# A change to a kernel

A Trainium2 kernel in raw Bass. Each change is traced through the code before it is run; then its result is given, and at the end why.

## The inputs

From the reference program:

~~~python
kernel_name = 'mk_prb_d1_jaxref_r4_37ef63'
_drawn_inputs = setup_inputs
def setup_inputs(seed: int=0):
    np.random.seed(seed)
    _w = jnp.asarray
    def _L0_attn_setup():
        import jax, jax.numpy as jnp
        import numpy as np
        B, S, E, H = (4, 1024, 256, 16)
        D = E // H
        def _xavier(key, out_f, in_f):
            lim = float(np.sqrt(6.0 / (in_f + out_f)))
            return jax.random.uniform(key, (out_f, in_f), jnp.float32, -lim, lim)
        def _feature_map(t):
            return jax.nn.elu(t) + 1.0
        key = jax.random.key(seed)
        ks = jax.random.split(key, 9)
        x = jax.random.normal(ks[0], (B, S, E), jnp.float32)
        Wq = _xavier(ks[1], E, E)
        Wk = _xavier(ks[2], E, E)
        Wv = _xavier(ks[3], E, E)
        Wo = _xavier(ks[4], E, E)
        bq = jnp.zeros((E,), jnp.float32)
        bk = jnp.zeros((E,), jnp.float32)
        bv = jnp.zeros((E,), jnp.float32)
        bo = jnp.zeros((E,), jnp.float32)
        return {'x': x, 'Wq': Wq, 'bq': bq, 'Wk': Wk, 'bk': bk, 'Wv': Wv, 'bv': bv, 'Wo': Wo, 'bo': bo}
    _L0_attn_in = _L0_attn_setup()
    def _L0_ffn_setup():
        import jax, jax.numpy as jnp
        import numpy as np
        N, T, D = (4, 1024, 256)
        NUM_EXPERTS = 8
        EXPERT_CAP = 2.0
        MLP_RATIO = 4
        HIDDEN = MLP_RATIO * D
        key = jax.random.key(seed)
        k1, k2, k3, k4 = jax.random.split(key, 4)
        x = jax.random.normal(k1, (N, T, D), dtype=jnp.float32)
        gate_w = jax.random.truncated_normal(k2, -2.0, 2.0, (D, NUM_EXPERTS), dtype=jnp.float32) * 0.02
        w1 = jax.random.normal(k3, (NUM_EXPERTS, D, HIDDEN), dtype=jnp.float32) * 0.02
        w2 = jax.random.normal(k4, (NUM_EXPERTS, HIDDEN, D), dtype=jnp.float32) * 0.02
        return {'x': x, 'gate_w': gate_w, 'w1': w1, 'w2': w2}
    _L0_ffn_in = _L0_ffn_setup()
    _d = {'L0_attn_x': _L0_attn_in['x'], 'L0_attn_Wq': _L0_attn_in['Wq'], 'L0_attn_bq': _L0_attn_in['bq'], 'L0_attn_Wk': _L0_attn_in['Wk'], 'L0_attn_bk': _L0_attn_in['bk'], 'L0_attn_Wv': _L0_attn_in['Wv'], 'L0_attn_bv': _L0_attn_in['bv'], 'L0_attn_Wo': _L0_attn_in['Wo'], 'L0_attn_bo': _L0_attn_in['bo'], 'L0_ffn_gate_w': _L0_ffn_in['gate_w'], 'L0_ffn_w1': _L0_ffn_in['w1'], 'L0_ffn_w2': _L0_ffn_in['w2']}
    _x0 = _d['L0_attn_x']
    _d['L0_attn_x'] = jax.random.normal(jax.random.fold_in(jax.random.key(seed), 1), (16, 1024, 256), dtype=_x0.dtype)
    del _x0
    return _d
def setup_inputs(seed=0):
    import zlib
    import numpy as np
    out = dict(_drawn_inputs(seed))
    spreads = {'L0_attn_bq': (0.0, 0.8),
     'L0_attn_bk': (0.0, 0.8),
     'L0_attn_bv': (0.0, 0.1),
     'L0_attn_bo': (0.0, 0.1)}
    factors = {'L0_attn_Wq': 7.54, 'L0_attn_Wk': 4.179}
    for name, (base, spread) in spreads.items():
        noise = np.random.default_rng([zlib.crc32(name.encode()), seed]).standard_normal(out[name].shape)
        drawn = base * np.exp(spread * noise) if base else spread * noise
        out[name] = jnp.asarray(drawn.astype(out[name].dtype))
    for name, factor in factors.items():
        out[name] = (out[name] * factor).astype(out[name].dtype)
    return out
~~~

## The kernel

This version passes the check below. Parts that the changes do not touch are left out, as marked.

~~~python
from contextlib import ExitStack
import concourse.bass as bass
from concourse import mybir
ALU = mybir.AluOpType
ACT = mybir.ActivationFunctionType
F32 = mybir.dt.float32
F16 = mybir.dt.float16
BF16 = mybir.dt.bfloat16
U32 = mybir.dt.uint32
I32 = mybir.dt.int32
AX = mybir.AxisListType
ds = bass.ds
P = 128
S = 1024
D = 256
E = 8
HID = 1024
CAP = 2 * S // E
HD = 16
NT = S // P
DC = D // P
HC = HID // P
HALF = NT // 2
XSCALE = 2.0 ** 11
EXP_MASK = 0x7F800000
TOP = 8
class Counts:
    def __init__(self):
        self.of = {}
    def add(self, sem, per, step, credit):
        self.of[sem.name] = (per, step, credit)
        return sem
    def at(self, sem, n, k=0):
        per, step, credit = self.of[sem.name]
        return n * (per * step) + (k + 1 + credit) * step
    def credit(self, sem):
        per, step, credit = self.of[sem.name]
        return credit * step
def held(eng, value):
    return value if isinstance(value, int) else eng.to_reg(value)
def block_program(nc, x, Wq, bq, Wk, bk, Wv, bv, Wo, bo, gate_w, w1, w2, out, table, mix, acc):
# ... lines 42 to 44 left out
    XR = 3
# ... lines 46 to 53 left out
    HEADS = D // HD
    QUAD = 32
    x_rows = x.rearrange("n (j p) d -> n p j d", p=P)
# ... lines 57 to 70 left out
    with ExitStack() as whole:
# ... lines 72 to 74 left out
        at, credit = counts.at, counts.credit
        def event(name, per=1, step=1, credit=0):
            return counts.add(sem(name), per, step, credit)
        def sb_in(ctx):
            return lambda name, shape, dt: ctx.enter_context(nc.sbuf_tensor(name, shape, dt))
# ... lines 80 to 86 stand in the diff
        scales = sb("scales", [P, E, 5], F32)
        consts = event("consts")
# ... lines 89 to 94 left out
        anti = sb("anti", [P, P], F32)
# ... lines 96 to 137 left out
        def weight_high(act, load, r, i):
            act.wait_ge(part_in[r], at(part_in[r], load))
            act.wait_ge(cur_done, at(cur_done, load))
            nc.scalar.activation(part_dst(i, 0, r), staged(r), ACT.Copy,
                                 scale=cur[i][:, 2 + r // 2:3 + r // 2]).then_inc(whi_done, 1)
# ... lines 143 to 243 left out
        with ExitStack() as ctx:
            sb, ps = sb_in(ctx), ps_in(ctx)
            xring = sb("xring", [P, XR, NT, D], F32)
            x2ring = sb("x2ring", [P, 2, NT, D], F32)
# ... lines 248 to 256 left out
            minus_half = sb("minus_half", [P, NT], F32)
            xm = sb("xm", [P, HALF, D], F32)
# ... lines 259 to 265 stand in the diff
            wq = sb("wq", [P, 2, DC, D], F16)
            wkv = sb("wkv", [P, 2, DC, 2 * D], F16)
            wg = sb("wg", [P, 2, DC, E], F16)
            woT = sb("woT", [P, DC, D], F32)
            bqT = sb("bqT", [P, DC], F32)
# ... lines 271 to 277 stand in the diff
            winv = sb("winv", [P, 3], F32)
            winv_neg = sb("winv_neg", [P, 3], F32)
            head_mask = sb("head_mask", [P, P], F32)
            ek = sb("ek", [P, 2, D], F32)
            phik = sb("phik", [P, 4, D], F32)
            kv1 = sb("kv1", [P, 4, 2 * DC, P + 1], F32)
            eps = sb("eps", [P, 1], F32)
            bqT_neg = sb("bqT_neg", [P, DC], F32)
            bqT_one = sb("bqT_one", [P, DC], F32)
# ... lines 287 to 295 left out
            ksz = sb("ksz", [P, DC, HEADS + QUAD], F32)
            spread = sb("spread", [P, NT, DC, P], BF16)
# ... lines 298 to 300 left out
            bias_hi = qz[0][:, 0, 0:D].bitcast(F16)
# ... lines 302 to 312 left out
            rowno = sb("rowno", [P, 1], I32)
            rowbit = sb("rowbit", [P, 3, 2], I32)
            rowpart = sb("rowpart", [P, 2, 3], F32)
            pE = ps("pE", [P, 512])
            pP = [ps(f"pP{i}", [P, 512]) for i in range(2)]
            pG = ps("pG", [P, 2, HALF, 64])
            pKV = ps("pKV", [P, 512])
            pQ = ps("pQ", [P, 512])
            pD = ps("pD", [P, 512])
            pO = ps("pO", [P, 512])
            banks_z = {True: [pE, pD, pE, pD], False: [pD, pKV, pD, pKV]}
            banks_o = {True: [pO, pE, pO, pD], False: [pO, pG, pO, pG]}
            banks_mo, banks_kv = {True: pD, False: pP[0]}, {True: pD, False: pP[1]}
# ... lines 326 to 333 stand in the diff
            x2_in = event("x2_in", step=16)
            zero_out = event("zero_out", step=16)
# ... lines 336 to 380 left out
            piece_in = [event(f"piece_in{i}", per=PIECES // 2, step=16) for i in range(2)]
# ... lines 382 to 384 left out
            off_step = event("off_step")
# ... lines 386 to 414 stand in the diff
                        piece = n * (PIECES // 2) + q // 2
                        value = held(sp, at(piece_done[i], n, q // 2 - 1))
                        sp.wait_ge(consts, 1)
                        sp.wait_ge(piece_done[i], value)
                        if i == 0:
                            dst, src = wpiece[:, 0, :], w1_rows[ds(piece * P, P), :]
                        else:
                            dst = wpiece[:, 1, :].rearrange("p (r d) -> p r d", r=4)
                            src = w2_rows[ds(piece * (4 * P), 4 * P), :].rearrange("(r p) d -> p r d", p=P)
                        sp.dma_start(dst, src).then_inc(piece_in[i], 16)
# ... lines 425 to 456 left out
                def body(n, s1, s2, load, load2, scan, nxt):
# ... lines 458 to 492 left out
                    if s1:
                        sp.dma_start(
                            acc_rows[ds(n, 1)].rearrange("o p j d -> p (o j) d"),
                            zeros[:, :].unsqueeze(1).to_broadcast([P, NT, D])).then_inc(zero_out, 16)
# ... lines 497 to 502 left out
                    if s2:
# ... lines 504 to 509 stand in the diff
                        (NB - 2, NB - 1, True, True, False, True, False), (NB - 1, NB, True, True, False, True, False),
                        (NB, NB + LAG - 1, False, True, False, True, False),
                        (NB + LAG - 1, NB + LAG, False, True, False, False, False)]:
                    if hi - lo == 1:
                        if lo == NB - 2:
# ... lines 515 to 528 left out
                for h in range(2):
# ... lines 530 to 532 left out
                    value = held(sp, at(mix_out[h], NB - 1))
                    sp.wait_ge(consts, 1)
                    sp.wait_ge(mix_out[h], value)
# ... lines 536 to 571 stand in the diff
                    pool.wait_ge(aggr_done, value)
                    g.tensor_scalar(veps[:, :], moments[:, :, 1], 1e-5, None, ALU.add).then_inc(veps_done, 1)
                    pool.wait_ge(veps_done, at(veps_done, n))
                    pool.wait_ge(rstd_done, at(rstd_done, n, -1))
                    g.tensor_tensor(rpow[:, :], veps[:, :], minus_half[:, :], ALU.pow).then_inc(rpow_done, 1)
                def centre(n, j):
# ... lines 578 to 580 left out
                        pool.wait_ge(lo_done, at(lo_done, n, j - HALF))
                    g.tensor_scalar(xm[:, j % HALF, :], xring[:, n % XR, j, :], moments[:, j, 0:1], None, ALU.subtract).then_inc(xm_done, 1)
# ... lines 583 to 592 stand in the diff
                    pool.wait_ge(kv_turned, at(kv_turned, m, -1))
                    g.tensor_copy(kvs[:, :, :], kvring[:, ds(m % QR, 1), :, :].rearrange("p o c t -> p (o c) t")).then_inc(kvs_done, 1)
                    value = held(pool, at(kvs_done, m))
                    pool.wait_ge(consts, 1)
                    pool.wait_ge(kvs_done, value)
                    for c in range(DC):
                        g.tensor_tensor(kvm[:, c, :], kvs[:, c, 0:P], head_mask[:, :], ALU.mult).then_inc(kvm_done, 1)
                        first = HEADS + c * (P // HD)
                        g.tensor_scalar(ksz[:, c, first:first + P // HD], head_mask[:, :].rearrange("p (b i) -> p b i", i=HD)[:, :, 0],
                                        kvs[:, c, P:P + 1], None, ALU.mult).then_inc(kvm_done, 1)
                def add_bo(m, u):
                    pool.wait_ge(x2_in, at(x2_in, m))
                    tiles = x2ring[:, ds(m % 2, 1), 2 * u:2 * u + 2, :].rearrange("p o j d -> p (o j) d")
                    g.tensor_tensor(tiles, tiles, bo_all[:, :].unsqueeze(1).to_broadcast([P, 2, D]), ALU.add).then_inc(bo_done, 1)
                for n in range(NB):
# ... lines 608 to 612 left out
                    if n < NB - 1:
# ... lines 614 to 619 stand in the diff
                        pool.wait_ge(sc_step, at(sc_step, 0, 0))
                        g.partition_all_reduce(ewall[:, :, :].rearrange("p a e -> p (a e)"),
                                               ewmax[:, :, :].rearrange("p a e -> p (a e)"), P,
                                               bass.bass_isa.ReduceOp.max).then_inc(sc_fold, 1)
# ... lines 624 to 632 left out
                    add_bo(NB - 1, u)
# ... lines 634 to 647 stand in the diff
                    if jj == 0:
# ... lines 649 to 651 left out
                    a.activation(xhl[h][:, jj, 0, :, :].rearrange("p c t -> p (c t)"), xm[:, j % HALF, :], ACT.Copy,
                                            scale=rstd[:, j:j + 1]).then_inc(hi_done, 1)
                def keys(n, j):
                    act.wait_ge(proj, at(proj, n, j))
                    act.wait_ge(k_done, at(k_done, n, j - 2))
                    a.activation(ek[:, j % 2, :], pP[j % 2][:, 0:D], ACT.Relu, scale=winv_neg[:, 2:3]).then_inc(kneg_done, 1)
                    act.wait_ge(kv_used, at(kv_used, n, j - 4))
                    a.activation(kv1[:, j % 4, :, 0:P], pP[j % 2][:, :].rearrange("p (c t) -> p c t", c=2 * DC),
                                 ACT.Copy, scale=winv[:, 2:3]).then_inc(kv_done, 1)
                    act.wait_ge(kneg_done, at(kneg_done, n, j))
                    a.activation(ek[:, j % 2, :], ek[:, j % 2, :], ACT.Exp, scale=-1.0).then_inc(ek_done, 1)
                def queries(n, u):
# ... lines 664 to 666 left out
                    a.activation(eq[:, u % 2, :], pQ[:, :], ACT.Relu, scale=winv_neg[:, 0:1], bias=bqT_neg[:, c:c + 1]).then_inc(qneg_done, 1)
                    a.activation(qraw[:, u % 2, :], pQ[:, :], ACT.Identity, scale=winv[:, 0:1], bias=bqT_one[:, c:c + 1]).then_inc(qraw_done, 1)
                    act.wait_ge(qneg_done, at(qneg_done, n, u))
                    a.activation(eq[:, u % 2, :], eq[:, u % 2, :], ACT.Exp, scale=-1.0).then_inc(eq_done, 1)
                def gate_exp(n, h):
                    act.wait_ge(gsub_done, at(gsub_done, n, h))
                    a.activation(gexp[:, h, :, :], gsub[:, h, :, :], ACT.Exp, scale=winv[:, 1:2]).then_inc(gexp_done, 1)
                def sums_out(n):
                    act.wait_ge(kv_used, at(kv_used, n, NT - 1))
                    a.activation(kvring[:, n % QR, :, :].rearrange("p c t -> p (c t)"), pKV[:, 0:DC * (P + 1)], ACT.Copy).then_inc(kv_out, 1)
                def shift(m):
                    act.wait_ge(den, at(den, m))
                    a.activation(dd[:, :], pE[:, 0:P], ACT.Identity, bias=eps[:, 0:1]).then_inc(shifted, 1)
                def blocks_out(m, alone=False):
                    act.wait_ge(kv_turned, at(kv_turned, m))
                    a.activation(kvT[:, :, :].rearrange("p c t -> p (c t)"), banks_kv[not alone][:, 0:DC * P], ACT.Copy).then_inc(kvT_done, 1)
# ... lines 683 to 692 stand in the diff
                        if j < HALF:
# ... lines 694 to 730 left out
            def _(dve):
# ... lines 732 to 734 left out
                def stats_of(n, j):
                    if j == 0:
                        dve.wait_ge(x_in, at(x_in, n))
                    last = v.bn_stats(stats[:, j, :], tile_of(n, j))
                    if j == NT - 1:
                        last.then_inc(stat_done, 1)
                def moments_of(n):
                    value = held(dve, at(veps_done, n, -1))
                    dve.wait_ge(consts, 1)
                    dve.wait_ge(veps_done, value)
                    if not (isinstance(n, int) and n == 0):
                        value = held(dve, at(xm_done, n, -1))
                        dve.wait_ge(consts, 1)
                        dve.wait_ge(xm_done, value)
                    value = held(dve, at(stat_done, n))
                    dve.wait_ge(consts, 1)
                    dve.wait_ge(stat_done, value)
# ... lines 752 to 805 stand in the diff
                    dve.wait_ge(rpow_done, at(rpow_done, n))
                    v.tensor_scalar(rstd[:, :], rpow[:, :], XSCALE, None, ALU.mult).then_inc(rstd_done, 1)
                def low(n, j):
                    h, jj = divmod(j, HALF)
                    if j == 0:
                        dve.wait_ge(rstd_done, at(rstd_done, n))
                    dve.wait_ge(hi_done, at(hi_done, n, j))
                    v.scalar_tensor_tensor(
                        out=xhl[h][:, jj, 1, :, :].rearrange("p c t -> p (c t)"), in0=xm[:, j % HALF, :],
                        scalar=rstd[:, j:j + 1], in1=xhl[h][:, jj, 0, :, :].rearrange("p c t -> p (c t)"),
                        op0=ALU.mult, op1=ALU.subtract).then_inc(lo_done, 1)
                def gate_max(n, h):
                    dve.wait_ge(gated, at(gated, n, h))
                    v.tensor_reduce(gmax[:, h, :], pG[:, h, :, 0:E], AX.X, ALU.max).then_inc(gmax_done, 1)
                    dve.wait_ge(gmax_done, at(gmax_done, n, h))
                    v.tensor_tensor(gsub[:, h, :, :], pG[:, h, :, 0:E],
                                                 gmax[:, h, :].unsqueeze(2).to_broadcast([P, HALF, E]), ALU.subtract).then_inc(gsub_done, 1)
                def gate_probs(n, h):
                    dve.wait_ge(gexp_done, at(gexp_done, n, h))
                    v.tensor_reduce(gsum[:, h, :], gexp[:, h, :, :], AX.X, ALU.add).then_inc(gsum_done, 1)
# ... lines 826 to 850 left out
                def split_rest(m):
# ... lines 852 to 856 left out
                    v.tensor_tensor(zpart[:, 2, :], zrest[:, :], zpart[:, 1, :], ALU.subtract).then_inc(zsplit, 1)
                def divide(m, u, alone=False):
# ... lines 859 to 861 left out
                    v.tensor_tensor(qz[h][:, c, :], q, banks_z[not alone][u][:, :], ALU.mult).then_inc(qz_done, 1)
                def add_x(m, u, alone=False):
# ... lines 864 to 866 left out
                    v.tensor_tensor(tiles, tiles, pair(banks_o[not alone][u]), ALU.add).then_inc(mix_done, 1)
                def piece(n, q):
                    i = q % 2
                    dve.wait_ge(piece_in[i], at(piece_in[i], n, q // 2))
                    v.tensor_reduce(piece_max[:, i, ds(n * (PIECES // 2) + q // 2, 1)], wpiece[:, i, :],
                                                     AX.X, ALU.max, apply_absolute_value=True).then_inc(piece_done[i], 1)
                def turned_probs():
                    lanes = slice(0, 2 * rows_of(0))
# ... lines 875 to 880 stand in the diff
                        last = v.tensor_scalar(rowbit[:, k, 1:2], rowno[:, :], rows_of(k), None, ALU.bitwise_and)
                    last.then_inc(off_step, 1)
                    dve.wait_ge(off_step, at(off_step, 0))
                    for k in range(3):
                        v.tensor_scalar(rowpart[:, 0, k:k + 1], rowbit[:, k, 0:1], float(S // E), float(INST[k][0] * S), ALU.mult, ALU.add)
# ... lines 886 to 888 left out
                    v.tensor_tensor(rowoff[:, :], rowpart[:, 0, :], rowpart[:, 1, :], ALU.add).then_inc(off_step, 1)
                def fold_scales():
                    for i in range(2):
                        dve.wait_ge(piece_done[i], at(piece_done[i], PIECE_NB - 1, PIECES // 2 - 1))
                    v.tensor_reduce(ewmax[:, :, :], piece_max[:, :, :].rearrange("p a (e h) -> p a e h", h=2),
                                    AX.X, ALU.max).then_inc(sc_step, 1)
                def weight_scales():
# ... lines 896 to 900 left out
                    bits = ewpow[:, :, :].bitcast(U32)
                    v.tensor_scalar(bits, bits, EXP_MASK, None, ALU.bitwise_and).then_inc(sc_step, 1)
                    dve.wait_ge(sc_step, at(sc_step, 0, 3))
                    v.reciprocal(ewrec[:, :, :].rearrange("p a e -> p (a e)"), ewpow[:, :, :].rearrange("p a e -> p (a e)")).then_inc(sc_step, 1)
                    dve.wait_ge(sc_step, at(sc_step, 0, 4))
                    v.tensor_scalar(scales[:, :, 0], ewpow[:, 0, :], 2.0 ** -14 / XSCALE, None, ALU.mult)
                    v.tensor_scalar(scales[:, :, 1], ewrec[:, 0, :], 2.0 ** 6, None, ALU.mult)
                    v.tensor_scalar(scales[:, :, 2], ewrec[:, 0, :], 2.0 ** 14, None, ALU.mult)
                    v.tensor_scalar(scales[:, :, 3], ewrec[:, 1, :], 2.0 ** 14, None, ALU.mult)
                    v.scalar_tensor_tensor(out=scales[:, :, 4], in0=ewpow[:, 0, :], scalar=2.0 ** -20,
                                           in1=ewpow[:, 1, :], op0=ALU.mult, op1=ALU.mult).then_inc(sc_step, 1)
# ... lines 912 to 920 stand in the diff
                        if s2 and j == 1:
# ... lines 922 to 1004 left out
                    add_x(m + 1, u, True)
# ... lines 1006 to 1018 stand in the diff
                    pe.wait_ge(kv_done, at(kv_done, n, j - 2))
                    cols = slice(jj * P, (jj + 1) * P)
                    t.matmul(pP[j % 2][:, :], bias_lhs[:, :], bias_rows[:, :], start=True, stop=False)
                    terms = [(0, 0), (0, 1), (1, 0)]
                    for k, (a, b) in enumerate(terms):
                        for c in range(DC):
                            last = t.matmul(pP[j % 2][:, :], xT[h][:, a, c, cols], wkv[:, b, c, :], start=False,
                                            stop=k == 2 and c == DC - 1)
                    last.then_inc(proj, 1)
                def gate(n, j):
# ... lines 1029 to 1034 stand in the diff
                        for c in range(DC):
                            last = t.matmul(pG[:, h, jj, 0:E], xT[h][:, a, c, cols], wg[:, b, c, :],
# ... lines 1037 to 1039 left out
                def sum_kv(n, j):
                    pe.wait_ge(k_done, at(k_done, n, j))
# ... lines 1042 to 1047 stand in the diff
                                        skip_group_check=True)
                    last.then_inc(kv_used, 1)
                def q_part(n, u):
                    h, c = divmod(u, DC)
                    if c == 0:
# ... lines 1053 to 1058 stand in the diff
                            last = t.matmul(pQ[:, :], wq[:, b, cc, c * P:(c + 1) * P], xT[h][:, a, cc, :],
# ... lines 1060 to 1101 left out
                def turn_kv(m, alone=False):
                    if not alone:
                        pe.wait_ge(mix_done, at(mix_done, m, -1))
                    for c in range(DC):
                        last = t.transpose(banks_kv[not alone][:, c * P:(c + 1) * P], kvm[:, c, :], ident[:, :])
                    last.then_inc(kv_turned, 1)
                def fold_o(m, alone=False):
                    pe.wait_ge(kvT_done, at(kvT_done, m))
# ... lines 1110 to 1117 stand in the diff
                        project(n, j)
# ... lines 1119 to 1513 left out
~~~

## The check

Each version is built for the chip and then run in the instruction-level simulator with its race detector on. The run must end, and the outputs must be finite and agree with the reference within bounds. A version can fail by a data race, a semaphore race, a deadlock, NaN or inf, wrong values, a read of memory that it has not written, or a refusal by the build. The simulator fills memory that was never written with NaN and refuses most reads of bytes that still belong to an earlier tile.

## Change 1, to the kernel above

~~~diff
--- before.py
+++ after.py
@@ -80,7 +80,6 @@
         def ps_in(ctx):
             return lambda name, shape, dt=F32: ctx.enter_context(nc.psum_tensor(name, shape, dt))
         sb = sb_in(whole)
-        ident16 = sb("ident16", [P, P], F16)
         ident = sb("ident", [P, P], F32)
         picks = sb("picks", [P, NG * E * 2 * 4], U32)
         gains = sb("gains", [P, NG * E * 2 * 4], F32)
@@ -259,7 +258,6 @@
             wraw = xring[:, XR - 1, :, :].rearrange("p (w c) d -> p w c d", c=DC)
             graw = sb("graw", [P, DC, E], F32)
             bias_raw = x2ring[:, 1, 0:2, :].rearrange("p j d -> p (j d)")
-            bias_tmp = x2ring[:, 1, 2:4, :].rearrange("p j d -> p (j d)")
             bias_rows = sb("bias_rows", [P, 2 * D], F16)
             bias_lhs = sb("bias_lhs", [P, P], F16)
             row01 = sb("row01", [P, 1], F32)
@@ -271,7 +269,9 @@
             bo_row = sb("bo_row", [1, D], F32)
             bo_all = sb("bo_all", [P, D], F32)
             wmax = sb("wmax", [P, 5], F32)
-            wmax_all = sb("wmax_all", [P, 5], F32)
+            wmax_row = sb("wmax_row", [5, 1], F32)
+            wmax_diag = sb("wmax_diag", [5, 5], F32)
+            wsc_low = sb("wsc_low", [P, 1], F32)
             wpow = sb("wpow", [P, 3], F32)
             wsc = sb("wsc", [P, 3], F32)
             wrec = sb("wrec", [P, 3], F32)
@@ -326,8 +326,14 @@
             def pair(bank):
                 return (bank[:, :, :, :].rearrange("p a b c -> p (a b c)") if bank is pG else bank[:, :]).rearrange("p (i d) -> p i d", i=2)
             w_in = event("w_in", step=16)
-            wprep = event("wprep")
+            b_in = event("b_in", step=16)
+            wmaxed = event("wmaxed")
             wfold = event("wfold")
+            wdiag = event("wdiag")
+            wscaled = event("wscaled")
+            bias_step = event("bias_step")
+            lhs_done = event("lhs_done")
+            wlow = event("wlow")
             wturn = event("wturn")
             whi = event("whi")
             x_in = event("x_in", step=16)
@@ -386,29 +392,24 @@
             block = ctx.enter_context(nc.Block())
             @block.sync
             def _(sp):
-                for i, w in enumerate((Wq, Wk, Wv, Wo)):
+                sp.dma_start(xring[:, 0, :, :], x_rows[0]).then_inc(x_in, 16)
+                for i, w in ((1, Wk), (2, Wv), (0, Wq), (3, Wo)):
                     sp.dma_start(wraw[:, i, :, :], w.rearrange("(c p) d -> p c d", p=P)).then_inc(w_in, 16)
                 sp.dma_start(graw[:, :, :], gate_w.rearrange("(c p) e -> p c e", p=P)).then_inc(w_in, 16)
                 value = held(sp, at(consts, 0, 0))
                 sp.wait_ge(consts, 1)
                 sp.wait_ge(consts, value)
                 for r in range(2):
-                    sp.dma_start(bias_raw[r:r + 1, 0:D], bk.rearrange("(a n) -> a n", a=1)).then_inc(w_in, 16)
-                    sp.dma_start(bias_raw[r:r + 1, D:2 * D], bv.rearrange("(a n) -> a n", a=1)).then_inc(w_in, 16)
-                sp.dma_start(bo_row[:, :], bo.rearrange("(a n) -> a n", a=1)).then_inc(w_in, 16)
+                    sp.dma_start(bias_raw[r:r + 1, 0:D], bk.rearrange("(a n) -> a n", a=1)).then_inc(b_in, 16)
+                    sp.dma_start(bias_raw[r:r + 1, D:2 * D], bv.rearrange("(a n) -> a n", a=1)).then_inc(b_in, 16)
+                sp.dma_start(bo_row[:, :], bo.rearrange("(a n) -> a n", a=1)).then_inc(b_in, 16)
                 for c in range(DC):
-                    sp.dma_start(bqT[:, c:c + 1], bq[c * P:(c + 1) * P].rearrange("(p a) -> p a", a=1)).then_inc(w_in, 16)
-                sp.dma_start(xring[:, 0, :, :], x_rows[0]).then_inc(x_in, 16)
+                    sp.dma_start(bqT[:, c:c + 1], bq[c * P:(c + 1) * P].rearrange("(p a) -> p a", a=1)).then_inc(b_in, 16)
                 value = held(sp, at(x_in, 0))
                 sp.wait_ge(consts, 1)
                 sp.wait_ge(x_in, value)
                 sp.dma_start(xring[:, 1, :, :], x_rows[1]).then_inc(x_in, 16)
                 sp.dma_start(x2ring[:, 0, :, :], x_rows[0]).then_inc(x2_in, 16)
-                value = held(sp, at(consts, 0, 1))
-                sp.wait_ge(consts, 1)
-                sp.wait_ge(consts, value)
-                sp.wait_ge(wprep, at(wprep, 0, 18))
-                sp.wait_ge(wturn, at(wturn, 0, 3))
                 def pieces(n, which):
                     for q in which:
                         i = q % 2
@@ -504,6 +505,11 @@
                         store_mix(m, 1)
                 for j in range(HALF):
                     turn(0, j)
+                value = held(sp, at(consts, 0, 6))
+                sp.wait_ge(consts, 1)
+                sp.wait_ge(consts, value)
+                sp.wait_ge(bias_step, at(bias_step, 0, 2))
+                sp.wait_ge(wturn, at(wturn, 0, 3))
                 for lo, hi, s1, s2, load, load2, scan in [
                         (0, LAG, True, False, True, False, True), (LAG, PIECE_NB, True, True, True, True, True),
                         (PIECE_NB, NB - 2, True, True, True, True, False),
@@ -536,36 +542,36 @@
             @block.gpsimd
             def _(pool):
                 g = nc.gpsimd
+                g.memset(bias_raw[:, :], 0.0).then_inc(consts, 1)
+                g.memset(ident[:, :], 0.0).then_inc(consts, 1)
+                g.memset(wmax[:, :], 0.0).then_inc(consts, 1)
+                pool.wait_ge(consts, at(consts, 0, 1))
+                g.affine_select(out=ident[:, :], in_=ident[:, :], compare_op=ALU.not_equal, fill=1.0,
+                                base=0, pattern=[[-1, P]], channel_multiplier=1).then_inc(consts, 1)
+                g.memset(kv1[:, :, :, :], 1.0).then_inc(consts, 1)
                 for ev in (*row_out, *mix_out, *piece_done, xm_done, veps_done, rstd_done, *x_turned, kv_done, k_done, kv_used,
                            kv_out, gsub_done, q_proj, qraw_done, q_done, shifted, den, kv_turned, qz_done, mix_done,
                            gel_done, hlo_done, y_mm, y_done, wlo_done, *fin_out):
                     pool.sem_inc(ev, credit(ev))
-                g.memset(bias_raw[:, :], 0.0).then_inc(consts, 1)
+                g.memset(minus_half[:, :], -0.5).then_inc(consts, 1)
                 g.memset(zeros[:, :], 0.0).then_inc(consts, 1)
-                g.memset(ident[:, :], 0.0).then_inc(consts, 1)
-                g.memset(ident16[:, :], 0.0).then_inc(consts, 1)
-                g.memset(head_mask[:, :], 1.0).then_inc(consts, 1)
-                g.memset(minus_half[:, :], -0.5).then_inc(consts, 1)
-                g.iota(rowno[:, :], pattern=[[0, 1]], base=0, channel_multiplier=1).then_inc(consts, 1)
-                g.memset(kv1[:, :, :, :], 1.0).then_inc(consts, 1)
-                g.memset(ksz[:, :, :], 0.0)
-                g.memset(anti[:, :], 0.0)
-                g.memset(wmax[:, :], 0.0).then_inc(consts, 1)
-                pool.wait_ge(consts, at(consts, 0, 8))
-                for m in (ident, ident16):
-                    g.affine_select(out=m[:, :], in_=m[:, :], compare_op=ALU.not_equal, fill=1.0,
-                                              base=0, pattern=[[-1, P]], channel_multiplier=1).then_inc(consts, 1)
-                blocks = head_mask[:, :].rearrange("p (b i) -> p b i", i=HD)
-                g.affine_select(out=blocks, in_=blocks, compare_op=ALU.is_ge, fill=0.0,
-                                          base=0, pattern=[[-HD, P // HD], [0, HD]], channel_multiplier=1).then_inc(consts, 1)
-                pool.wait_ge(consts, at(consts, 0, 11))
-                g.affine_select(out=blocks, in_=blocks, compare_op=ALU.is_ge, fill=0.0,
-                                          base=HD - 1, pattern=[[HD, P // HD], [0, HD]], channel_multiplier=-1).then_inc(consts, 1)
-                pool.wait_ge(consts, at(consts, 0, 12))
-                pool.wait_ge(w_in, at(w_in, 0, 11))
-                g.partition_broadcast(bo_all[:, :], bo_row[:, :], P).then_inc(consts, 1)
-                pool.wait_ge(wprep, at(wprep, 0, 2))
-                g.partition_all_reduce(wmax_all[:, :], wmax[:, :], P, bass.bass_isa.ReduceOp.max).then_inc(wfold, 1)
+                def later_consts():
+                    blocks = head_mask[:, :].rearrange("p (b i) -> p b i", i=HD)
+                    g.memset(ksz[:, :, :], 0.0)
+                    g.memset(anti[:, :], 0.0)
+                    g.memset(head_mask[:, :], 1.0).then_inc(consts, 1)
+                    g.iota(rowno[:, :], pattern=[[0, 1]], base=0, channel_multiplier=1).then_inc(consts, 1)
+                    pool.wait_ge(consts, at(consts, 0, 7))
+                    g.affine_select(out=blocks, in_=blocks, compare_op=ALU.is_ge, fill=0.0,
+                                    base=0, pattern=[[-HD, P // HD], [0, HD]], channel_multiplier=1).then_inc(consts, 1)
+                    pool.wait_ge(consts, at(consts, 0, 9))
+                    g.affine_select(out=blocks, in_=blocks, compare_op=ALU.is_ge, fill=0.0,
+                                    base=HD - 1, pattern=[[HD, P // HD], [0, HD]], channel_multiplier=-1).then_inc(consts, 1)
+                    g.tensor_copy(spread[:, :, :, :].rearrange("p j c (b i) -> p (j c b) i", i=HD),
+                                  ident[:, :].unsqueeze(2).to_broadcast([P, P, HD])).then_inc(consts, 1)
+                    g.affine_select(out=anti[:, :], in_=anti[:, :], compare_op=ALU.not_equal, fill=1.0,
+                                    base=1 - P, pattern=[[1, P]], channel_multiplier=1).then_inc(consts, 1)
+                    pool.wait_ge(consts, at(consts, 0, 12))
                 def norm(n):
                     value = held(pool, at(aggr_done, n))
                     pool.wait_ge(consts, 1)
@@ -583,10 +589,6 @@
                 norm(0)
                 for j in range(HALF):
                     centre(0, j)
-                g.tensor_copy(spread[:, :, :, :].rearrange("p j c (b i) -> p (j c b) i", i=HD),
-                              ident[:, :].unsqueeze(2).to_broadcast([P, P, HD])).then_inc(consts, 1)
-                g.affine_select(out=anti[:, :], in_=anti[:, :], compare_op=ALU.not_equal, fill=1.0,
-                                base=1 - P, pattern=[[1, P]], channel_multiplier=1).then_inc(consts, 1)
                 def blocks_of(m):
                     pool.wait_ge(kv_out, at(kv_out, m))
                     pool.wait_ge(den, at(den, m, -1))
@@ -614,6 +616,8 @@
                         norm(n + 1)
                         for j in range(HALF):
                             centre(n + 1, j)
+                    if n == 0:
+                        later_consts()
                     if n + 1 >= LAG:
                         blocks_of(n + 1 - LAG)
                     if n == PIECE_NB:
@@ -634,14 +638,17 @@
             @block.scalar
             def _(act):
                 a = nc.scalar
-                act.wait_ge(wprep, at(wprep, 0, 8))
-                for i, (src, dst) in enumerate(((pP[0], wq[:, 0, :, :]), (pP[1], wkv[:, 0, :, 0:D]), (pQ, wkv[:, 0, :, D:2 * D]))):
-                    act.wait_ge(wturn, at(wturn, 0, i))
-                    a.activation(dst, src[:, :].rearrange("p (c e) -> p c e", c=DC), ACT.Copy,
-                                        scale=wsc[:, (0, 2, 2)[i]:(0, 2, 2)[i] + 1]).then_inc(whi, 1)
-                a.activation(wg[:, 0, :, :], graw[:, :, :], ACT.Copy, scale=wsc[:, 1:2]).then_inc(whi, 1)
-                act.wait_ge(wturn, at(wturn, 0, 3))
-                a.activation(woT[:, :, :], pD[:, :].rearrange("p (c e) -> p c e", c=DC), ACT.Copy).then_inc(whi, 1)
+                def weights_high():
+                    act.wait_ge(wscaled, at(wscaled, 0, 4))
+                    for i, (src, dst, col) in enumerate(((pP[1], wkv[:, 0, :, 0:D], 2), (pQ, wkv[:, 0, :, D:2 * D], 2),
+                                                         (pO, wq[:, 0, :, :], 0))):
+                        act.wait_ge(wturn, at(wturn, 0, i))
+                        a.activation(dst, src[:, :].rearrange("p (c e) -> p c e", c=DC), ACT.Copy, scale=wsc[:, col:col + 1]).then_inc(whi, 1)
+                    a.activation(wg[:, 0, :, :], graw[:, :, :], ACT.Copy, scale=wsc[:, 1:2]).then_inc(whi, 1)
+                    act.wait_ge(wturn, at(wturn, 0, 3))
+                    a.activation(woT[:, :, :], pD[:, :].rearrange("p (c e) -> p c e", c=DC), ACT.Copy).then_inc(whi, 1)
+                    act.wait_ge(wfold, at(wfold, 0, 2))
+                    a.activation(bo_all[:, :], pKV[:, 0:D], ACT.Copy).then_inc(whi, 1)
                 def high(n, j):
                     h, jj = divmod(j, HALF)
                     act.wait_ge(xm_done, at(xm_done, n, j))
@@ -683,10 +690,11 @@
                 def folded_out(m, alone=False):
                     act.wait_ge(mo_mm, at(mo_mm, m))
                     a.activation(mo[:, :, :].rearrange("p c d -> p (c d)"), banks_mo[not alone][:, :], ACT.Copy).then_inc(mo_done, 1)
-                act.wait_ge(consts, at(consts, 0, 9))
+                act.wait_ge(consts, at(consts, 0, 4))
                 act.wait_ge(rstd_done, at(rstd_done, 0))
                 for j in range(HALF):
                     high(0, j)
+                weights_high()
                 for n in range(NB):
                     m, s2, nxt = n - LAG, n >= LAG, n < NB - 1
                     for j in range(NT):
@@ -752,54 +760,57 @@
                     for j in range(NT):
                         last = v.bn_aggr(moments[:, j, :], stats[:, j, :])
                     last.then_inc(aggr_done, 1)
-                dve.wait_ge(w_in, at(w_in, 0, 11))
-                dve.wait_ge(consts, at(consts, 0, 12))
-                v.tensor_scalar(bqT_neg[:, :], bqT[:, :], -1.0, None, ALU.mult)
-                v.tensor_scalar(bqT_one[:, :], bqT[:, :], 1.0, None, ALU.add)
-                v.memset(eps[:, :], 1e-6)
-                for col, src in ((0, wraw[:, 0, :, :]), (2, wraw[:, 1, :, :]), (3, wraw[:, 2, :, :])):
-                    v.tensor_reduce(wmax[:, col:col + 1], src, AX.XY, ALU.max, apply_absolute_value=True)
-                v.tensor_reduce(wmax[:, 1:2], graw[:, :, :], AX.XY, ALU.max, apply_absolute_value=True).then_inc(wprep, 1)
-                v.tensor_reduce(wmax[:, 4:5], bias_raw[:, :], AX.X, ALU.max, apply_absolute_value=True).then_inc(wprep, 1)
-                v.tensor_tensor(row01[:, :], ident[:, 0:1], ident[:, 1:2], ALU.add).then_inc(wprep, 1)
-                v.memset(bias_lhs[:, :], XSCALE).then_inc(wprep, 1)
-                dve.wait_ge(wfold, at(wfold, 0))
-                v.tensor_copy(wpow[:, 0:2], wmax_all[:, 0:2])
-                v.tensor_reduce(wpow[:, 2:3], wmax_all[:, 2:5], AX.X, ALU.max).then_inc(wprep, 1)
-                dve.wait_ge(wprep, at(wprep, 0, 4))
-                v.tensor_scalar(wpow[:, :], wpow[:, :], 2.0 ** -60, None, ALU.max).then_inc(wprep, 1)
-                dve.wait_ge(wprep, at(wprep, 0, 5))
-                bits = wpow[:, :].bitcast(U32)
-                v.tensor_scalar(bits, bits, EXP_MASK, None, ALU.bitwise_and).then_inc(wprep, 1)
-                dve.wait_ge(wprep, at(wprep, 0, 6))
-                v.reciprocal(wrec[:, :], wpow[:, :]).then_inc(wprep, 1)
-                dve.wait_ge(wprep, at(wprep, 0, 7))
-                v.tensor_scalar(wsc[:, :], wrec[:, :], 2.0 ** 14, None, ALU.mult).then_inc(wprep, 1)
-                v.tensor_scalar(winv_neg[:, :], wpow[:, :], -2.0 ** -14 / XSCALE, None, ALU.mult)
-                v.tensor_scalar(winv[:, :], wpow[:, :], 2.0 ** -14 / XSCALE, None, ALU.mult).then_inc(wprep, 1)
-                dve.wait_ge(wprep, at(wprep, 0, 9))
-                for i, (src, s, hi, lo) in enumerate((
-                        (pP[0], 0, wq[:, 0, :, :], wq[:, 1, :, :]),
-                        (pP[1], 2, wkv[:, 0, :, 0:D], wkv[:, 1, :, 0:D]),
-                        (pQ, 2, wkv[:, 0, :, D:2 * D], wkv[:, 1, :, D:2 * D]),
-                        (None, 1, wg[:, 0, :, :], wg[:, 1, :, :]))):
+                def bias_factors():
+                    v.memset(bias_lhs[:, :], XSCALE).then_inc(lhs_done, 1)
+                    v.memset(eps[:, :], 1e-6)
+                    dve.wait_ge(consts, at(consts, 0, 3))
+                    v.tensor_tensor(row01[:, :], ident[:, 0:1], ident[:, 1:2], ALU.add).then_inc(lhs_done, 1)
+                    dve.wait_ge(lhs_done, at(lhs_done, 0, 1))
+                    v.tensor_scalar(bias_lhs[:, :], bias_lhs[:, :], row01[:, 0:1], None, ALU.mult).then_inc(lhs_done, 1)
+                def weight_maxima():
+                    dve.wait_ge(w_in, at(w_in, 0, 4))
+                    for col, src in ((2, wraw[:, 1, :, :]), (3, wraw[:, 2, :, :]), (0, wraw[:, 0, :, :])):
+                        v.tensor_reduce(wmax[:, col:col + 1], src, AX.XY, ALU.max, apply_absolute_value=True)
+                    v.tensor_reduce(wmax[:, 1:2], graw[:, :, :], AX.XY, ALU.max, apply_absolute_value=True)
+                    dve.wait_ge(b_in, at(b_in, 0, 6))
+                    v.tensor_reduce(wmax[:, 4:5], bias_raw[:, :], AX.X, ALU.max, apply_absolute_value=True).then_inc(wmaxed, 1)
+                    v.tensor_scalar(bqT_neg[:, :], bqT[:, :], -1.0, None, ALU.mult)
+                    v.tensor_scalar(bqT_one[:, :], bqT[:, :], 1.0, None, ALU.add)
+                def fold_maxima():
+                    dve.wait_ge(wfold, at(wfold, 0, 0))
+                    v.tensor_reduce(wmax_row[:, :], pE[0:5, 0:P], AX.X, ALU.max).then_inc(wdiag, 1)
+                    dve.wait_ge(wdiag, at(wdiag, 0, 0))
+                    v.tensor_scalar(wmax_diag[:, :], ident[0:5, 0:5], wmax_row[:, 0:1], None, ALU.mult).then_inc(wdiag, 1)
+                def weight_factors():
+                    dve.wait_ge(wfold, at(wfold, 0, 1))
+                    v.tensor_scalar(wpow[:, 0:2], pE[:, P:P + 2], 2.0 ** -60, None, ALU.max)
+                    v.tensor_reduce(wpow[:, 2:3], pE[:, P + 2:P + 5], AX.X, ALU.max).then_inc(wscaled, 1)
+                    dve.wait_ge(wscaled, at(wscaled, 0, 0))
+                    v.tensor_scalar(wpow[:, 2:3], wpow[:, 2:3], 2.0 ** -60, None, ALU.max).then_inc(wscaled, 1)
+                    dve.wait_ge(wscaled, at(wscaled, 0, 1))
+                    bits = wpow[:, :].bitcast(U32)
+                    v.tensor_scalar(bits, bits, EXP_MASK, None, ALU.bitwise_and).then_inc(wscaled, 1)
+                    dve.wait_ge(wscaled, at(wscaled, 0, 2))
+                    v.reciprocal(wrec[:, :], wpow[:, :]).then_inc(wscaled, 1)
+                    dve.wait_ge(wscaled, at(wscaled, 0, 3))
+                    v.tensor_scalar(wsc[:, :], wrec[:, :], 2.0 ** 14, None, ALU.mult).then_inc(wscaled, 1)
+                    dve.wait_ge(wscaled, at(wscaled, 0, 4))
+                    v.tensor_scalar(wsc_low[:, :], wsc[:, 2:3], ident[:, 1:2], None, ALU.mult).then_inc(bias_step, 1)
+                    v.tensor_scalar(winv_neg[:, :], wpow[:, :], -2.0 ** -14 / XSCALE, None, ALU.mult)
+                    v.tensor_scalar(winv[:, :], wpow[:, :], 2.0 ** -14 / XSCALE, None, ALU.mult).then_inc(wscaled, 1)
+                def bias_high():
+                    dve.wait_ge(bias_step, at(bias_step, 0, 0))
+                    v.tensor_scalar(bias_hi[:, :], bias_raw[:, :], wsc_low[:, 0:1], None, ALU.mult).then_inc(bias_step, 1)
+                def bias_both():
+                    dve.wait_ge(bias_step, at(bias_step, 0, 1))
+                    v.scalar_tensor_tensor(out=bias_rows[:, :], in0=bias_raw[:, :], scalar=wsc[:, 2:3],
+                                           in1=bias_hi[:, :], op0=ALU.mult, op1=ALU.subtract).then_inc(bias_step, 1)
+                def weight_rest(i):
+                    src, s, hi, lo = ((pP[1], 2, wkv[:, 0, :, 0:D], wkv[:, 1, :, 0:D]), (pQ, 2, wkv[:, 0, :, D:2 * D], wkv[:, 1, :, D:2 * D]),
+                                      (pO, 0, wq[:, 0, :, :], wq[:, 1, :, :]), (None, 1, wg[:, 0, :, :], wg[:, 1, :, :]))[i]
                     full = graw[:, :, :] if src is None else src[:, :].rearrange("p (c e) -> p c e", c=DC)
                     dve.wait_ge(whi, at(whi, 0, i))
-                    v.scalar_tensor_tensor(out=lo, in0=full, scalar=wsc[:, s:s + 1], in1=hi,
-                                                    op0=ALU.mult, op1=ALU.subtract).then_inc(wprep, 1)
-                for j in range(NT):
-                    stats_of(0, j)
-                moments_of(0)
-                v.tensor_scalar(bias_hi[:, :], bias_raw[:, :], wsc[:, 2:3], None, ALU.mult).then_inc(wprep, 1)
-                dve.wait_ge(wprep, at(wprep, 0, 14))
-                v.scalar_tensor_tensor(out=bias_tmp[:, :], in0=bias_raw[:, :], scalar=wsc[:, 2:3],
-                                                in1=bias_hi[:, :], op0=ALU.mult, op1=ALU.subtract).then_inc(wprep, 1)
-                dve.wait_ge(wprep, at(wprep, 0, 15))
-                v.tensor_scalar(bias_tmp[:, :], bias_tmp[:, :], ident[:, 1:2], None, ALU.mult).then_inc(wprep, 1)
-                dve.wait_ge(wprep, at(wprep, 0, 16))
-                v.scalar_tensor_tensor(out=bias_rows[:, :], in0=bias_hi[:, :], scalar=ident[:, 0:1],
-                                                in1=bias_tmp[:, :], op0=ALU.mult, op1=ALU.add).then_inc(wprep, 1)
-                v.tensor_scalar(bias_lhs[:, :], bias_lhs[:, :], row01[:, 0:1], None, ALU.mult).then_inc(wprep, 1)
+                    v.scalar_tensor_tensor(out=lo, in0=full, scalar=wsc[:, s:s + 1], in1=hi, op0=ALU.mult, op1=ALU.subtract).then_inc(wlow, 1)
                 def root_of(n):
                     if not (isinstance(n, int) and n == 0):
                         dve.wait_ge(lo_done, at(lo_done, n, -1))
@@ -875,6 +886,7 @@
                     dve.wait_ge(p_turned, at(p_turned, 0))
                     v.tensor_copy(rows[lanes, :], pQ[lanes, :]).then_inc(rows_done, 1)
                 def offsets():
+                    dve.wait_ge(consts, at(consts, 0, 8))
                     for k in range(3):
                         b_bits = (rows_of(k) // E - 1) * E
                         v.tensor_scalar(rowbit[:, k, 0:1], rowno[:, :], b_bits, None, ALU.bitwise_and)
@@ -912,9 +924,24 @@
                 def top_slot(n, j):
                     if PREP < n < NB:
                         top_part(dve, 0, n - PREP - 1, j)
+                bias_factors()
+                for j in range(NT):
+                    stats_of(0, j)
+                moments_of(0)
+                weight_maxima()
                 root_of(0)
-                for j in range(HALF):
-                    low(0, j)
+                fold_maxima()
+                low(0, 0)
+                low(0, 1)
+                weight_factors()
+                bias_high()
+                weight_rest(0)
+                weight_rest(1)
+                bias_both()
+                low(0, 2)
+                low(0, 3)
+                weight_rest(3)
+                weight_rest(2)
                 def body(n, s2, nxt):
                     m = n - LAG
                     for j in range(NT):
@@ -1006,13 +1033,20 @@
             @block.tensor
             def _(pe):
                 t = nc.tensor
-                pe.wait_ge(consts, at(consts, 0, 12))
-                pe.wait_ge(w_in, at(w_in, 0, 11))
-                for i, dst in enumerate((pP[0], pP[1], pQ, pD)):
+                pe.wait_ge(consts, at(consts, 0, 4))
+                pe.wait_ge(w_in, at(w_in, 0, 4))
+                for i, dst in ((1, pP[1]), (2, pQ), (0, pO), (3, pD)):
                     for c in range(DC):
                         for r in range(DC):
                             last = t.transpose(dst[:, c * D + r * P:c * D + (r + 1) * P], wraw[:, i, r, c * P:(c + 1) * P], ident[:, :])
                     last.then_inc(wturn, 1)
+                ones = kv1[:, 0, 0, 0:P]
+                pe.wait_ge(wmaxed, at(wmaxed, 0))
+                t.transpose(pE[0:5, 0:P], wmax[:, :], ident[:, :]).then_inc(wfold, 1)
+                pe.wait_ge(wdiag, at(wdiag, 0, 1))
+                t.matmul(pE[:, P:P + 5], ones[0:5, :], wmax_diag[:, :], start=True, stop=True).then_inc(wfold, 1)
+                pe.wait_ge(b_in, at(b_in, 0, 6))
+                t.matmul(pKV[:, 0:D], ones[0:1, :], bo_row[:, :], start=True, stop=True).then_inc(wfold, 1)
                 def project(n, j):
                     h, jj = divmod(j, HALF)
                     pe.wait_ge(x_turned[j], at(x_turned[j], n))
@@ -1029,6 +1063,8 @@
                     h, jj = divmod(j, HALF)
                     cols = slice(jj * P, (jj + 1) * P)
                     terms = [(0, 0), (0, 1), (1, 0)]
+                    if n == 0 and j == 0:
+                        pe.wait_ge(wlow, at(wlow, 0, 2))
                     if jj == 0:
                         pe.wait_ge(gsub_done, at(gsub_done, n, h - 1))
                     for k, (a, b) in enumerate(terms):
@@ -1042,6 +1078,8 @@
                     pe.wait_ge(kv_done, at(kv_done, n, j))
                     if j == 0:
                         pe.wait_ge(kv_out, at(kv_out, n, -1))
+                    if n == 0 and j == 0:
+                        pe.wait_ge(whi, at(whi, 0, 5))
                     for c in range(DC):
                         last = t.matmul(pKV[:, c * (P + 1):(c + 1) * (P + 1)], phik[:, j % 4, c * P:(c + 1) * P],
                                         kv1[:, j % 4, DC + c, :], start=j == 0 and c == 0, stop=j == NT - 1,
@@ -1053,6 +1091,8 @@
                         for j in range(h * HALF, (h + 1) * HALF):
                             pe.wait_ge(x_turned[j], at(x_turned[j], n))
                     pe.wait_ge(qraw_done, at(qraw_done, n, u - 1))
+                    if n == 0 and u == 0:
+                        pe.wait_ge(wlow, at(wlow, 0, 3))
                     terms = [(0, 0), (0, 1), (1, 0)]
                     for k, (a, b) in enumerate(terms):
                         for cc in range(DC):
@@ -1110,8 +1150,9 @@
                     for c in range(DC):
                         last = t.matmul(banks_mo[not alone][:, c * D:(c + 1) * D], kvT[:, c, :], woT[:, c, :], start=True, stop=True)
                     last.then_inc(mo_mm, 1)
-                pe.wait_ge(wprep, at(wprep, 0, 18))
-                pe.wait_ge(whi, at(whi, 0, 4))
+                pe.wait_ge(lhs_done, at(lhs_done, 0, 2))
+                pe.wait_ge(bias_step, at(bias_step, 0, 2))
+                pe.wait_ge(wlow, at(wlow, 0, 1))
                 def body(n, s2):
                     m = n - LAG
                     for j in range(NT):
~~~

### Trace

1. Hunks in order.
 - Allocations: `ident16`, `bias_tmp` and `wmax_all` go; `wmax_row` [5,1], `wmax_diag` [5,5] and `wsc_low` [P,1] come.
 - Events: `wprep` goes; `b_in`, `wmaxed`, `wdiag`, `wscaled`, `bias_step`, `lhs_done` and `wlow` come.
 - Sync: x block 0 loads first; weights in order Wk, Wv, Wq, Wo, gate; biases count on `b_in`; the waits before reuse move after `turn(0, j)`.
 - Pool: constants reordered, credits after five of them, `later_consts()` inside trip 0, both partition operations gone.
 - Scalar: `weights_high()` after four `high(0, j)`, plus `bo_all` from `pKV`.
 - Vector: start-up split into functions; `offsets` waits on `consts`.
 - Tensor: Wq goes to `pO`; maxima fold through `pE`, bo through `pKV`; new waits in `gate`, `sum_kv`, `q_part`.

2. `consts` is counted by hand. bias_raw 1, ident 2, wmax 3, ident select 4, kv1 5, minus_half 6, zeros 7, head_mask 8, rowno 9, selects 10 and 11, spread 12, anti 13. `at(consts,0,k)` is k+1. The select on ident waits 2. Vector waits 4 before `row01`, which also covers the wmax memset. Tensor waits 5, covering ident and the kv1 ones. Sync waits 7 for zeros. `offsets` waits 9 for rowno. The head_mask selects wait 8 and 10. Pool closes with 13. Each value names its writer.

3. Does `wait_ge(consts, 1)` still promise the credits, now that `sem_inc` comes later? It does not. The waits themselves include the credit: `moments_of(0)` needs `at(veps_done, 0, -1)`, which is exactly the credit, so it blocks until Pool gives it. Could a producer add to a credited semaphore first? Pool's `norm(0)` follows the credits, and `rstd_done`, `xm_done`, hi, lo, `x_turned`, proj, `kv_done` and `k_done` all descend from it. `piece_done` rises only after a piece load that Sync issues once the credit is in. No early increment is found.

4. DMA counts. `w_in` has five increments of 16, and the waits ask for 80. `b_in` has 4 + 1 + 2 = 7, and the waits ask for 112. Both are full totals, so the Trainium skill's DMA page warning about partial counts on a shared semaphore does not bite. The second x load waits for the first. The bias rows wait on `consts` 1, after the bias_raw memset.

5. Reuse of `wraw` (xring slot 2) and `bias_raw` (x2ring slot 1). Slots 0 and 1 of x and slot 0 of x2 load early, none of them aliased. The body's loads follow `bias_step` 3 and `wturn` 4. `bias_step` 3 comes from `bias_both`, the last reader of `bias_raw`, after the reductions over `wraw`. `wturn` 4 ends the transposes. The aliases are released properly.

6. Fold of maxima. `wmax` [128,5] transposes into `pE[0:5, 0:128]` after `wmaxed`, whose instruction follows the other reductions on the same FIFO. Vector reduces to [5,1], waits `wdiag` 1, and multiplies ident[0:5,0:5] by the pointer scalar. Tensor waits `wdiag` 2, so Vector has left bank `pE`; then `ones[0:5,:]` times the diagonal gives [128,5] at columns 128..132. One nonzero term per sum leaves the maximum in each partition. Vector reads under `wfold` 2. Operands start at partition 0, fp32, inside one bank.

7. `ones` is `kv1[:, 0, 0, 0:P]`. `keys(0, 0)` overwrites it, but waits `proj`, issued on Tensor after both matmuls that read `ones`. The PSUM page says matmuls complete in program order. That order holds.

8. Scale chain. `wscaled`: reduce 1, max 2, mask 3, reciprocal 4, wsc 5, winv 6. Scalar's wait is 5, and so is the one before `wsc_low`. Columns 2, 3 and 4 (Wk, Wv, bias) reduce into `wpow[:,2:3]`, and 0 and 1 map straight. The floor is still applied to all three.

9. Bias values. `wsc_low` is s in partition 1, else 0. `bias_hi` is then f16(b·s) in row 1 only. `bias_rows = b·s - bias_hi` gives row 0 f16(b·s), row 1 the remainder, the rest zero from the memset. That matches the old pair of rows, and `bias_lhs` is 2048 in rows 0 and 1. The RAW links are `bias_step` 1 and 2 and `lhs_done` 2.

10. Weight splits. `wturn` order is pP[1], pQ, pO, pD; Scalar reads in that order with scale columns 2, 2, 0. `whi` is Wk 1, Wv 2, Wq 3, gate 4, Wo 5, bo 6. `weight_rest(i)` waits `whi` i+1 with a matching tuple. `wlow` is Wk 1, Wv 2, gate 3, Wq 4. Tensor waits 2 before the body, 3 in `gate`, 4 in `q_part`: correct for the order `weight_rest(3)`, `weight_rest(2)`.

11. Bank collisions. Scalar and Vector both read pP[1], pQ and pO, but Vector always after the matching `whi`. `project` writes pP[1] after `wlow` 2; `q_part` writes pQ after 4. `pKV` is written by `sum_kv` after `whi` 6, past the `bo_all` copy, which also puts the pD read before later use. Later writes of pO follow `wlow` 4.

12. Does `add_bo` read `bo_all` unordered? It names only `x2_in`. Yet `blocks_of(0)` waits `kv_out`, which follows `kv_used`, which follows `whi` 6. The printed last call and the LAG structure put `add_bo` behind `blocks_of`; its first call stands in left-out lines.

13. Deadlock. Vector: stats, moments (credit), maxima (DMA only), root (Pool), fold (Tensor), low 0 and 1 (Scalar's highs, issued before `weights_high`), factors. Scalar's `weights_high` needs `wscaled` 5, and Vector reaches that without `whi`. Low 2 and 3 need highs already issued. Sync's turns need only the lows. Pool's centres 0..3 fill four `xm` slots. `bo_all` needs `wfold` 3, which needs `b_in`. No cycle appears.

14. `later_consts` runs after `centre(1, 0..3)` and before `blocks_of`; `kvm_done` therefore follows ksz, head_mask and spread. The anti memset precedes head_mask's, whose count 8 is waited for before the select. Left-out readers of `anti`, and any left-out use of `ident16`, or of a `consts` value above 13, cannot be checked. `n == 0` on Tensor lacks the `isinstance` guard used in Vector; Vector's `PREP < n < NB` hints at plain integers there, though Tensor's loop is left out.

15. Weighing: no printed line yields a fault. The riskiest new access is the bo matmul and copy through `pKV` with `bo_all` read by Pool, closed by `pe.wait_ge(whi, at(whi, 0, 5))` in `sum_kv`. Left-out uses of removed names or counts are the remaining risk. The forecast is that the version passes.

Verdict before the run: it passes the check (chance of passing: 84 in 100).

### Result

The version passed the check. It also gave the right result on a Trainium2 chip.

## Why change 1 passed

A near version failed with a data race:

~~~text
PsumBankConflict: PSUM bank conflict (core 0): PE WRITE(pP0) and the earlier Activation READ(pP0) both use PSUM bank 1, partitions 0-31, and nothing orders them: the earlier instruction is Activation instruction #7 and engine PE is only synchronized with Activation instructions through #6.
Prior Instruction I-1564 : ACT Activation wait:S[wturn]>=3 out=[dt.float16@wq_set:[[1024, 128], [1, 512]]] in=[dt.float32@pP0_set:[[512, 128], [1, 512]], 0, dt.float32@wsc_set:[[3, 128], [1, 1]], 0] func=ActivationFunctionType.Copy  update:S[whi]++1
[cut]
~~~

From that version to this one:

~~~diff
--- before.py
+++ after.py
@@ -642,5 +642,5 @@
                     act.wait_ge(wscaled, at(wscaled, 0, 4))
                     for i, (src, dst, col) in enumerate(((pP[1], wkv[:, 0, :, 0:D], 2), (pQ, wkv[:, 0, :, D:2 * D], 2),
-                                                         (pP[0], wq[:, 0, :, :], 0))):
+                                                         (pO, wq[:, 0, :, :], 0))):
                         act.wait_ge(wturn, at(wturn, 0, i))
                         a.activation(dst, src[:, :].rearrange("p (c e) -> p c e", c=DC), ACT.Copy, scale=wsc[:, col:col + 1]).then_inc(whi, 1)
@@ -808,5 +808,5 @@
                 def weight_rest(i):
                     src, s, hi, lo = ((pP[1], 2, wkv[:, 0, :, 0:D], wkv[:, 1, :, 0:D]), (pQ, 2, wkv[:, 0, :, D:2 * D], wkv[:, 1, :, D:2 * D]),
-                                      (pP[0], 0, wq[:, 0, :, :], wq[:, 1, :, :]), (None, 1, wg[:, 0, :, :], wg[:, 1, :, :]))[i]
+                                      (pO, 0, wq[:, 0, :, :], wq[:, 1, :, :]), (None, 1, wg[:, 0, :, :], wg[:, 1, :, :]))[i]
                     full = graw[:, :, :] if src is None else src[:, :].rearrange("p (c e) -> p c e", c=DC)
                     dve.wait_ge(whi, at(whi, 0, i))
@@ -1036,5 +1036,5 @@
                 pe.wait_ge(consts, at(consts, 0, 4))
                 pe.wait_ge(w_in, at(w_in, 0, 4))
-                for i, dst in ((1, pP[1]), (2, pQ), (0, pP[0]), (3, pD)):
+                for i, dst in ((1, pP[1]), (2, pQ), (0, pO), (3, pD)):
                     for c in range(DC):
                         for r in range(DC):
~~~

The easiest break is a start-up PSUM bank that Tensor rewrites while Scalar or Vector still drains it. Before the body, Tensor waits for `lhs_done` 3, `bias_step` 3 and `pe.wait_ge(wlow, at(wlow, 0, 1))`, value 2. Of the weight splits, these cover only those of Wk and Wv, in `pP[1]` and `pQ`. `project(0, 0)` then writes `pP[0]`.

In the near version `pP[0]` held the transposed Wq. Its copy is Scalar's seventh activation: four `high`, then Wk, Wv, Wq. The message says Tensor is synchronized only through #6 and names that read, with `wturn` >= 3, against the write of `pP0`. That fits `wlow` 2, which reaches back to `whi` 2 and no further.

Here Wq goes to `pO`, and `project` never touches that bank. `pO` is reused through `banks_o`, whose writing lines are left out, likely only in the lagged stage. That would come after `q_part(0, 0)`, whose `pe.wait_ge(wlow, at(wlow, 0, 3))`, value 4, follows the last split of Wq. In the kernel before the change, `pP[0]` was safe behind the waits for `wprep` 19 and `whi` 5.

That nothing may leave two engines unordered on one bank and quadrant is stated by the message and by the Trainium skill's PSUM page. The chip run of this version also gave the right result; the near version on a chip is not run.

The trace in hindsight. Step 11 decided it: it places the write of `pP[1]` after `wlow` 2 and later writes of `pO` after `wlow` 4. It does not mention `pP[0]`, the bank the near version shows to be critical, and its word on `pO` rests on left-out writers. Step 15 ranks the `pKV` use as riskiest, while the near run points at Wq's bank; the line it cites, value 6, does close `pKV`. Steps 12 and 14 rest partly on left-out lines: the first `add_bo`, readers of `anti`, any use of `ident16`, a `consts` count above 13. The pass settles these for the check, and the chip run gave the right result as well.

To carry over. When one start-up wait is split into several smaller ones, list for each PSUM bank its last start-up reader and the first later Tensor write, and check that the count waited for before that write reaches that reader.
